# A change to a kernel

A Trainium2 kernel in raw Bass. Each change is traced through the code before it is run; then its result is given, and at the end why.

## The inputs

The reference program's inputs, by name, type and shape:

~~~text
L0_attn_x: float32 [2, 1024, 256]
L0_attn_W_qkv: float32 [768, 256]
L0_attn_b_qkv: float32 [768]
L0_attn_W_out: float32 [256, 256]
L0_attn_b_out: float32 [256]
L0_ffn_gate_w: float32 [16, 256]
L0_ffn_expert_up_w: float32 [16, 352, 256]
L0_ffn_expert_down_w: float32 [16, 256, 176]
L0_ffn_shared_up_w: float32 [704, 256]
L0_ffn_shared_down_w: float32 [256, 352]
L0_c: float32 [2, 256]
L0_wmod: float32 [256, 1536]
~~~

## The kernel

This version passes the check below. Parts that the changes do not touch are left out, as marked.

~~~python
from contextlib import ExitStack
import concourse.bass as bass
from concourse import mybir
F32 = mybir.dt.float32
F32R = mybir.dt.float32r
BF16 = mybir.dt.bfloat16
F16 = mybir.dt.float16
I32 = mybir.dt.int32
U32 = mybir.dt.uint32
ALU = mybir.AluOpType
ACT = mybir.ActivationFunctionType
AX = mybir.AxisListType
P = 128
B, S, H = 2, 1024, 256
NH, HD = 16, 16
T = B * S
KH = H // P
NT = T // P
CH = 512
NC = T // CH
TPC = CH // P
HG = 4
NG = NH // HG
NIT = B * NG
KT = S // P
EPS = 1e-5
SCALE = float(HD) ** -0.5
# ... lines 28 to 46 left out
NB = T * TOPK // P + NE - 1
# ... lines 48 to 50 left out
STR = T + P
SPARE = NB - T * TOPK // P
XROWS = NE * STR + SPARE * P
ZROWS = T * TOPK + (NE + SPARE) * P
# ... lines 55 to 60 left out
NROW = 4
PART_RUNS = ((0, 3, 0, 0), (3, 2, 0, 1), (5, 1, 0, 2))
NPR = sum(n for _, n, _, _ in PART_RUNS) * HD
NAUG = NPR + 3
STAGE_DMAS = S // CH * 2 * len(PART_RUNS)
# ... lines 66 to 73 left out
STEPS = [(qc, kt) for qc in range(S // CH) for kt in range(TPC * (qc + 1))]
# ... lines 75 to 81 left out
def on_diagonal(s):
    qc, kt = STEPS[s]
    return kt >= TPC * qc
# ... lines 85 to 89 left out
def interleave():
    unit_cost = [w + 200 for _, _, _, w in ROWS for _ in range(HG)]
    head_cost = [CH - max(0, kt - TPC * qc) * P + EXTRA for qc, kt in STEPS for _ in range(HG)]
# ... lines 93 to 202 left out
def bank_uses():
    use, count = {}, {"t": 0, 0: 0, 1: 0, 2: 0}
    def book(piece, bank):
        use[piece] = (bank, count[bank])
        count[bank] += 1
    def work(piece, early):
# ... lines 209 to 211 left out
        book(piece, "t" if early else piece[2] if fixed is None else fixed)
# ... lines 213 to 246 left out
MIN_NEEDED = T * TOPK // P
# ... lines 248 to 254 left out
assert DIAG_FROM >= T // P + 2
SP_LOAD, SP_AHEAD = 4, 6
SEL_DONE, POS_DONE, ROUTE_STEPS, TOT_STEPS, COUNT_STEPS, N_FCONST, PADS_MADE = 24, 26, 30, 13, 4, 11, 5
def program(nc, x, wqk, bqk, wv, bv, wout, bout, cT, wmod, wgate, wsh, wexp, qkd, modrows, hTd, xd, padd, zd, wd, out):
    with ExitStack() as ctx:
        def sem(name):
            return ctx.enter_context(nc.semaphore(name))
# ... lines 262 to 264 left out
            def put(self, name, shape, dt):
                t = nc.alloc_sbuf_tensor_at(name, shape, dt, offset=self.at)
                size = {BF16: 2, F16: 2}.get(dt, 4)
                for n in shape[1:]:
                    size *= n
                self.at += -(-size // 32) * 32
                assert self.at <= self.end, (name, self.at - self.end)
                return t
        KEEP, ROWSZ, ATT, OUTSZ, EARLY = 18560, 7168, 110592, 28672, 47872
# ... lines 274 to 290 left out
        Wo = rows.put("Wo", [P, KH, H], F32)
        Bo = rows.put("Bo", [P, H], F32)
# ... lines 293 to 309 left out
        Vall = att.put("Vall", [P, NIT, KT, HG, 32], F32)
        Qs, Ks, Vst = {}, {}, {}
        for i in (2, 0, 1):
            Qs[i] = att.put(f"Qs{i}", [P, S // CH, HG, CH], BF16)
            Ks[i] = att.put(f"Ks{i}", [P, HG, S], BF16)
            Vst[i] = att.put(f"Vst{i}", [P, KT, HG * 32], F32)
        Pr = [att.put(f"Pr{i}", [P, 2, CH], F32) for i in range(4)]
        outs = Area(att0 + ATT, OUTSZ)
        AP = outs.put("AP", [P, 2, 3, 4, CH], BF16)
        PT = [AP[:, i] for i in range(2)]
        A = AP[:, :, :, :, :].rearrange("p i a m c -> p (i a m c)").bitcast(F32)[:, 0:NIT * CH].rearrange(
            "p (q t n d) -> p q t n d", n=NIT, q=S // CH, t=TPC)
        Hx1 = nc.alloc_sbuf_tensor_at("Hx1", [P, TPC, ROWW], F32, offset=att0 + ATT + NIT * CH * 4)
        assert NIT * CH * 4 + TPC * ROWW * 4 <= 2 * 3 * 4 * CH * 2
        OT = [outs.put(f"OT{i}", [P, CH], F32) for i in range(2)]
        early0 = att0 + ATT + OUTSZ
        early = Area(early0, EARLY)
        hh = [early.put(f"hh{i}", [P, KH, CH], F32R) for i in range(2)]
        hl = [early.put(f"hl{i}", [P, KH, CH], F32R) for i in range(2)]
        Rq = [early.put(f"Rq{i}", [P, CH], F32) for i in range(2)]
        Wqkh, Wqkl = (early.put(n, [P, KH, 2 * H], F32R) for n in ("Wqkh", "Wqkl"))
# ... lines 331 to 337 stand in the diff
        raw = Qs[2][:, :, :, :].rearrange("p a j c -> p (a j c)").bitcast(F32)
        Wqk = raw[:, 0:KH * 2 * H].rearrange("p (k n) -> p k n", k=KH)
        Wv = raw[:, KH * 2 * H:KH * 3 * H].rearrange("p (k n) -> p k n", k=KH)
        MCOL = NROW * KH * B
        MC = raw[:, KH * 3 * H:KH * 3 * H + MCOL]
        MCg = [raw[:, KH * 3 * H + (1 + i) * MCOL:KH * 3 * H + (1 + i) * MCOL + MCOL // 2].rearrange(
            "p (m b) -> p m b", b=B) for i in range(3)]
        MCT = raw[0:MCOL, KH * 3 * H + 4 * MCOL:KH * 3 * H + 4 * MCOL + P]
        xn = [Pr[i][:, :, :].rearrange("p a (t h) -> p (a t) h", h=H) for i in range(2)]
        Fq = [Pr[2 + m // 2][:, m % 2, :] for m in range(4)]
        W = nc.alloc_sbuf_tensor_at("W", [P, NW, EW], F32R, offset=att0)
        Wraw = [nc.alloc_sbuf_tensor_at(f"Wraw{k}", [P, RAW], F32, offset=att0 + (k * EW + HIW) * 4) for k in range(NW)]
        Wsh = W[:, 0:NSH, :].rearrange("p a n -> p (a n)")
        Wshraw = [nc.alloc_sbuf_tensor_at(f"Wshraw{i}", [P, SHALF], F32, offset=att0 + (SHW + i * SHALF) * 4) for i in range(NSH)]
# ... lines 352 to 421 left out
        allb = [ctx.enter_context(nc.psum_tensor(f"bank{i}", [P, CH], F32))[:, :] for i in range(8)]
        mbank, ebank, pvb, tb = allb[0:RING], allb[RING:2 * RING], allb[6], allb[7]
        wbank = {"t": tb, 0: allb[0], 1: allb[1], 2: allb[6]}
        xbank, ubank, abank, ybank = allb[3], allb[4:6], allb[6], allb[7]
        s_up, s_out = (allb[4:6], allb[2:4]), allb[6:8]
# ... lines 427 to 430 left out
        v_in = sem("v_in")
        w_in = sem("w_in")
        ident_done = sem("ident_done")
        const_done = sem("const_done")
        negc_exp = sem("negc_exp")
        silu_c = sem("silu_c")
        mod_ps = sem("mod_ps")
        mod_read = sem("mod_read")
        modrow_step = sem("modrow_step")
# ... lines 440 to 448 left out
        wsplit_lo = sem("wsplit_lo")
# ... lines 450 to 457 left out
        v_ps = sem("v_ps")
        v_read = sem("v_read")
# ... lines 460 to 540 left out
        ONES_MADE = 6
        N_CONST = ONES_MADE + 16 * SLOTS
# ... lines 543 to 583 left out
        def sums_of(i, first, n):
            if PE_PAIRS[i] == LAST_PAIR:
                return allb[i + first][:, 0:H].unsqueeze(1)
            return allb[i][:, first * H:(first + n) * H].rearrange("p (t h) -> p t h", h=H)
        def gate_of(k):
            return GBr[:, 2 * k // (NT // B), :].unsqueeze(1).broadcast_to([P, 2, H])
# ... lines 590 to 599 left out
        def wide(ap, n):
            return ap.unsqueeze(3).broadcast_to([P, TPC, ap.shape[2], n])
        def each(ap, n):
            return ap.unsqueeze(2).broadcast_to([P, TPC, n])
        def other(ap, n):
            return ap.unsqueeze(2).broadcast_to([P, TPC, n, ap.shape[2]])
# ... lines 606 to 615 left out
                    eng.wait_ge(parts_out[i], 16 * 4 * PART_DMAS * B)
        def attention(body):
            for n in range(-1, NIT):
                body(n, lambda d=0, n=n: ((n + d) % SLOTS, (n + d) // SLOTS), n < 1, n == NIT - 1)
        @block.sync
        def _(sp):
            def load_x(c):
                sp.dma_start(X[:, c * TPC:(c + 1) * TPC, :],
                             x[c * CH:(c + 1) * CH, :].rearrange("(t p) h -> p t h", p=P)).then_inc(x_in[c], 16)
            load_x(0)
            sp.dma_start(cS[:, :, :], cT).then_inc(c_in, 16)
            sp.dma_start(Wm[:, :, 0:2 * H], wmod[:, :, 0:2 * H]).then_inc(mod_in, 16)
            sp.dma_start(Wqk, wqk).then_inc(qk_in, 16)
# ... lines 629 to 635 stand in the diff
            sp.dma_start(Wo[:, :, :], wout).then_inc(w_in, 16)
            sp.dma_start(Bo[:, :], bout.rearrange("(a n) -> a n", a=1).broadcast_to([P, H])).then_inc(w_in, 16)
            def write_parts(c):
                for i in range(4):
                    write_tile(c, i)
            def write_tile(c, i):
                b, half, m = c // (S // CH), c % (S // CH), M_ORDER[i]
                sp.wait_ge(parts_done[b], 4 * half + i + 1)
                for u in range(PART_DMAS):
                    sp.dma_start(qkd[m // KH, b, (m % KH) * PART_DMAS + u, :, :, half * CH:(half + 1) * CH].rearrange("i r s -> r i s"),
                                 PT[c % 2][u * HG * HD:(u + 1) * HG * HD, :, m, :]).then_inc(parts_out[c % 2], 16)
            def stage_half(n, slot, half):
                q, k = (qkd[t, n // NG, n % NG].rearrange("i (d j) s -> (i d) j s", j=HG) for t in range(2))
                cols = slice(half * CH, (half + 1) * CH)
                for first, count, qi, ki in PART_RUNS:
                    sp.dma_start(Qs[slot][first * HD:(first + count) * HD, half, :, :],
                                 q[qi * HD:(qi + count) * HD, :, cols]).then_inc(staged[slot], 16)
                    sp.dma_start(Ks[slot][first * HD:(first + count) * HD, :, cols],
                                 k[ki * HD:(ki + count) * HD, :, cols]).then_inc(staged[slot], 16)
            def stage(n, slot):
                for half in range(S // CH):
                    stage_half(n, slot, half)
            def stage_values(n, slot):
                sp.dma_start(Vst[slot][:, :, :],
                             Vall[:, n:n + 1, :, :, :].rearrange("p a k j d -> p (a k) (j d)")).then_inc(staged_v[slot], 16)
# ... lines 661 to 672 left out
            def keep_pads():
                sp.wait_ge(pad_made, PADS_MADE)
                zeros = PADZ[:, :].unsqueeze(1)
                sp.dma_start(padd.rearrange("e p w -> p e w")[:, :, 0:H],
                             zeros.broadcast_to([P, NE, H])).then_inc(pad_kept, 16)
                sp.dma_start(padd.rearrange("e p w -> p e w")[:, :, H:ROWW], PADM[:, 0:NE, :]).then_inc(pad_kept, 16)
                spare = xd[NE * STR:XROWS, :].rearrange("(e p) w -> p e w", p=P)
                sp.dma_start(spare[:, :, 0:H], zeros.broadcast_to([P, SPARE, H])).then_inc(pad_kept, 16)
# ... lines 681 to 723 left out
            def body(n, at, first, last):
                if n == -1:
                    sp.wait_ge(const_done, ONES_MADE)
                    for i in range(SLOTS):
                        first = 0 if i else 1
                        sp.dma_start(Ks[i][NPR:NAUG, first:HG, :],
                                     Ks[0][NPR:NAUG, 0:1, :].broadcast_to([NAUG - NPR, HG - first, S])).then_inc(const_done, 16)
                    write_tile(0, 0)
                    write_tile(0, 1)
                    sp.wait_ge(parts_out[0], 16 * 2 * PART_DMAS)
                    stage_half(0, 0, 0)
                    write_tile(0, 2)
                    write_tile(0, 3)
                    write_tile(1, 0)
                    write_tile(1, 1)
                    sp.wait_ge(parts_out[1], 16 * 2 * PART_DMAS)
                    sp.wait_ge(staged[0], 16 * STAGE_DMAS // 2)
                    stage_half(0, 0, 1)
                    write_tile(1, 2)
                    write_tile(1, 3)
                    stage(1, 1)
                    sp.wait_ge(v_read, 2 * (S // CH))
# ... lines 746 to 752 stand in the diff
                    sp.dma_start(gate[:, :, :], modrows[:, 3 * H:4 * H].rearrange(
                        "(a b) h -> a b h", a=1).broadcast_to([P, B, H])).then_inc(modrow_out, 16)
                    sp.wait_ge(bank_read["t"], USE[("max", 0, 0)][1] + 1)
                    aug(sp, 0, 0)
                    write_parts(3)
                    for i in range(2):
                        sp.wait_ge(parts_out[i], 16 * 4 * PART_DMAS * B)
                    sp.wait_ge(v_read, 2 * NC)
                    sp.dma_start(Wg[:, :, :], wgate).then_inc(wg_in, 16)
                    for i, dst in enumerate((SBr, CBr, GBr)):
                        sp.dma_start(dst[:, :, :], modrows[:, i * H:(i + 1) * H].rearrange(
                            "(a b) h -> a b h", a=1).broadcast_to([P, B, H])).then_inc(modrow_in, 16)
                    return
# ... lines 766 to 855 left out
        def _(pool):
# ... lines 857 to 859 left out
                                    base=0, pattern=[[-1, P]], channel_multiplier=1).then_inc(ident_done, 1)
            nc.gpsimd.memset(mask[:, :], 0.0).then_inc(const_done, 1)
            nc.gpsimd.memset(Vall[:, :, :, :, HD:HD + 1], 1.0).then_inc(const_done, 1)
            nc.gpsimd.memset(Vall[:, :, :, :, HD + 1:32], 0.0).then_inc(const_done, 1)
            pool.wait_ge(ident_done, 2)
            nc.gpsimd.tensor_copy(identb[:, :], ident[:, :]).then_inc(const_done, 1)
            pool.wait_ge(const_done, 4)
            nc.gpsimd.affine_select(out=mask[:, :], in_=mask[:, :], compare_op=ALU.is_ge, fill=NEG,
                                    base=0, pattern=[[-1, P]], channel_multiplier=1).then_inc(const_done, 1)
            pool.wait_ge(const_done, 5)
            pool.wait_ge(xn_ready, TPC)
            nc.gpsimd.memset(Ks[0][NPR:P, 0, :].bitcast(F32), TWO_ONES).then_inc(const_done, 1)
            pool.wait_ge(const_done, ONES_MADE)
            pool.wait_ge(wsplit_hi, 1)
# ... lines 874 to 879 stand in the diff
                if k < tiles:
                    c, i, m = S // CH + k // 4, k % 4, M_ORDER[k % 4]
                    pool.wait_ge(qk_read, 2 * k + 2)
                    if k >= 2:
                        pool.wait_ge(parts_done[1], k - 1)
                    nc.gpsimd.tensor_tensor(Rq[k % 2][:, :], Fq[m], PT[c % 2][:, part_at(m, 0), m, :],
                                            ALU.subtract).then_inc(rest_done, 1)
                if k:
                    c, m = S // CH + (k - 1) // 4, M_ORDER[(k - 1) % 4]
                    pool.wait_ge(round_done, k)
                    nc.gpsimd.tensor_tensor(PT[c % 2][:, part_at(m, 2), m, :], Rq[(k - 1) % 2][:, :], PT[c % 2][:, part_at(m, 1), m, :],
                                            ALU.subtract).then_inc(parts_done[1], 1)
            def setup():
                pool.wait_ge(mp_step, 9 + 4)
                pool.wait_ge(modrow_out, 32)
                pool.wait_ge(w_in, 16 * W_DMAS)
                for b in range(B):
                    nc.gpsimd.tensor_tensor(gbias[:, b, :], gate[:, b, :], Bo[:, :], ALU.mult).then_inc(xb_ready, 1)
                pool.wait_ge(v_read, 2 * NC)
                pool.wait_ge(parts_done[B - 1], 4 * (S // CH))
                for b in range(B):
                    for k in range(KH):
                        nc.gpsimd.tensor_tensor(Wog[:, b, k, :], Wo[:, k, :], gate[:, b, :], ALU.mult).then_inc(wog_done, 1)
            def add_bias(i):
# ... lines 904 to 909 left out
                nc.gpsimd.tensor_tensor(t, t, gbias[:, b, :].unsqueeze(1).broadcast_to([P, 2, H]),
# ... lines 911 to 935 left out
            def make_pads():
# ... lines 937 to 942 left out
                nc.gpsimd.iota(PADM[:, :, TOPK:TOPK + 1], pattern=[[P, NE + SPARE], [0, 1]], base=T * TOPK,
# ... lines 944 to 951 left out
            def make_rows(c, t):
                n, b = c * TPC + t, c // (S // CH)
# ... lines 954 to 1032 left out
        def _(act):
# ... lines 1034 to 1041 left out
            nc.scalar.activation(Wqkh[:, :, :], Wqk, ACT.Copy).then_inc(wsplit_hi, 1)
            def hT_evict(c, k):
                b = c // (S // CH)
# ... lines 1045 to 1050 left out
                if c == NC - 1 and k == 0:
                    act.wait_ge(hT_ready, 2 * KH * c + 2)
                if c < NC - 1:
                    nc.scalar.activation(OT[k][:, :], allb[k], ACT.Identity,
                                         scale=modT[:, 2 + k, b:b + 1], bias=modT[:, k, b:b + 1]).then_inc(hT_ready, 1)
                if c >= 2:
                    act.wait_ge(v_ps, 2 * (c - 1))
                nc.scalar.activation(hh[c % 2][:, k, :], allb[k], ACT.Identity,
                                     scale=modT[:, 2 + k, b:b + 1], bias=modT[:, k, b:b + 1]).then_inc(hT_ready, 1)
            def round_tile(c, i):
                dst, src = PT[c % 2][:, part_at(M_ORDER[i], 1), M_ORDER[i], :], Rq[i % 2][:, :]
                if c < S // CH:
                    act.wait_ge(split_step, 4 * c + i + 1)
                    nc.scalar.activation(dst, src, ACT.Copy).then_inc(qk_high, 1)
# ... lines 1065 to 1070 stand in the diff
            act.wait_ge(v_in, 32)
            nc.scalar.activation(Wvh[:, :, :], Wv, ACT.Copy).then_inc(wsplit_hi, 1)
            for c in range(NC):
                for i, m in enumerate(M_ORDER):
                    n = 4 * c + i
                    bank = allb[QK_RING + n % QK_RING]
                    act.wait_ge(qk_ps, n + 1)
                    if c >= 2:
                        if c > 2:
                            act.wait_ge(parts_done[1], 4 * (c - 3) + i + 1)
                        nc.scalar.activation(Fq[m], bank, ACT.Identity, bias=Bqk[:, m:m + 1]).then_inc(qk_read, 1)
                        act.wait_ge(parts_out[c % 2], 16 * 4 * PART_DMAS)
                        nc.scalar.activation(PT[c % 2][:, part_at(m, 0), m, :], bank, ACT.Identity,
                                             bias=Bqk[:, m:m + 1]).then_inc(qk_read, 1)
                    else:
                        nc.scalar.activation(PT[c % 2][:, part_at(m, 0), m, :], bank, ACT.Identity,
                                             bias=Bqk[:, m:m + 1]).then_inc(qk_high, 1)
                    if i == 1 and c == NC - 2:
                        hT_evict(c + 1, 1)
                        hT_evict(c + 1, 0)
                    if i:
                        round_tile(c, i - 1)
                    elif c > 2:
                        round_tile(c - 1, 3)
                    if i == 3 and c < S // CH:
                        round_tile(c, i)
                    if i == c + 2 and c + 2 < NC:
                        root_first(c + 2)
                        if c + 2 == NC - 1:
                            act.wait_ge(silu_c, 3)
# ... lines 1101 to 1106 stand in the diff
                    act.wait_ge(oT_ps, o - 1)
                nc.scalar.activation(OT[qc][:, :], pvb, ACT.Copy).then_inc(ot_ready, 1)
            def copy_out(c, k):
                act.wait_ge(aT_ps, KH * c + k + 1)
                nc.scalar.activation(AT[:, k, :], bank_of(("ta", c, k)), ACT.Copy).then_inc(read_of(("ta", c, k)), 1)
            def copy_rows(c, k):
                act.wait_ge(x2T_ps, KH * c + k + 1)
                if c:
                    act.wait_ge(logit_ps, c)
                    act.wait_ge(hT_out[c - 1], 32)
                nc.scalar.activation(hv[:, k, :], bank_of(("h", c, k)), ACT.Copy).then_inc(read_of(("h", c, k)), 1)
            def exponential(c):
                was_read(act, ("lg", c))
                nc.scalar.activation(rt["exp"][:, :, :], rt["logit"][:, :, :], ACT.Exp).then_inc(rexp_done, 1)
            def high_words(k):
                act.wait_ge(w_raw[k], 16)
                if k < NSH:
                    nc.scalar.activation(Wsh[:, k * SHALF:(k + 1) * SHALF], Wshraw[k][:, :], ACT.Copy).then_inc(w_hi, 1)
                    return
                nc.scalar.activation(W[:, PLACE[k], 0:HIW], Wraw[PLACE[k]][:, 0:HIW], ACT.Copy).then_inc(w_hi, 1)
# ... lines 1127 to 1131 left out
                nc.scalar.activation(Dr[k % 2][P // 2:P, :], raw[P // 2:P, HIW:RAW], ACT.Copy)
                nc.scalar.activation(raw[0:P // 2, HIW:RAW].bitcast(F32R), raw[0:P // 2, HIW:RAW], ACT.Copy).then_inc(w_tail, 1)
            def rows_high(c):
# ... lines 1135 to 1139 left out
                nc.scalar.activation(XH[c % 2][:, :, :], SX[c % 2][:, :, :], ACT.Copy).then_inc(sx_high, 1)
            def work(piece):
                what = piece[0]
                if what == "ta":
                    copy_out(piece[1], piece[2])
                if what == "h":
                    copy_rows(piece[1], piece[2])
                if what == "exp":
                    exponential(piece[1])
                if what == "hi":
                    high_words(piece[1])
                if what == "xh":
                    rows_high(piece[1])
                if what == "pads":
                    pad_experts(act, mybir.EngineType.Activation, piece[1], piece[2])
# ... lines 1155 to 1160 stand in the diff
                    qc, kt = STEPS[s]
                    w = CH - (max(0, kt - TPC * qc)) * P
                    for j in range(HG):
                        p = HG * s + j
                        act.wait_ge(e_ps, n * HEADS + (p + 1))
                        if j == 0 and not (n == 0 and s < 2):
                            act.wait_ge(pv_done, n * NS + (s - 1))
                        nc.scalar.activation(Pr[(2 * s + j // 2) % 4][:, j % 2, 0:w], ebank[p % RING][:, 0:w],
                                             ACT.Exp, scale=SCALE).then_inc(exp_done, EXP)
                        if j == 1:
                            for piece in LATE_ACT.get((n, s), ()):
                                work(piece)
                    if s == 0 and n:
# ... lines 1174 to 1186 left out
            def s_round(c, f):
# ... lines 1188 to 1191 left out
                nc.scalar.activation(s_ah[i % AHR][0:n, :], s_act[i % 2][0:n, :], ACT.Copy).then_inc(s_high, 1)
# ... lines 1193 to 1199 left out
            def turn_high(u):
# ... lines 1201 to 1203 left out
                nc.scalar.activation(xh[u % 2][:, :], xbank[:, 0:H], ACT.Copy).then_inc(xh_done, 1)
# ... lines 1205 to 1209 left out
            def act_high(u):
# ... lines 1211 to 1213 left out
                nc.scalar.activation(ah[u % 2][:, :], abank[:, 0:2 * P], ACT.Copy).then_inc(ah_done, 1)
            def copy_block(u):
# ... lines 1216 to 1220 left out
                nc.scalar.activation(Y[u % YRING], ybank[:, 0:H], ACT.Copy).then_inc(y_read, 1)
# ... lines 1222 to 1249 left out
        def _(dve):
# ... lines 1251 to 1283 left out
            dve.wait_ge(mod_ps, 1)
            nc.vector.tensor_copy(modT[:, 0:2, :], allb[7][:, 0:4].rearrange("p (m b) -> p m b", b=B)).then_inc(mod_read, 1)
            nc.vector.tensor_scalar(modT[:, 2:4, :], allb[7][:, 4:8].rearrange("p (m b) -> p m b", b=B),
# ... lines 1287 to 1292 left out
                normalise_tokens(c, xn[c % 2])
            for k in range(KH):
                low_part(dve, nc.vector, 0, k)
            def rest_tile(c, i):
                m, k = M_ORDER[i], 4 * c + i
                dve.wait_ge(qk_high, 8 * c + HIGH_AT[i])
                if k >= 2:
                    dve.wait_ge(parts_done[0], k - 1)
                nc.vector.scalar_tensor_tensor(out=Rq[i % 2][:, :], in0=allb[QK_RING + k % QK_RING], scalar=Bqk[:, m:m + 1],
                                               in1=PT[c % 2][:, part_at(m, 0), m, :], op0=ALU.add,
                                               op1=ALU.subtract).then_inc(split_step, 1)
            def low_tile(c, i):
                m, k = M_ORDER[i], 4 * c + i
                dve.wait_ge(qk_high, 8 * c + ROUND_AT[i])
                nc.vector.tensor_tensor(PT[c % 2][:, part_at(m, 2), m, :], Rq[i % 2][:, :], PT[c % 2][:, part_at(m, 1), m, :],
                                        ALU.subtract).then_inc(parts_done[0], 1)
            def row_columns():
                dve.wait_ge(mod_ps, 2)
                ps = allb[2][:, 0:MCOL].rearrange("p (m b) -> p m b", b=B)
                dst = MC.rearrange("p (b m) -> p m b", b=B)
                one, two, four = KH, 2 * KH, 4 * KH
                nc.vector.tensor_copy(dst[:, 0:one], ps[:, 0:one]).then_inc(modrow_step, 1)
                nc.vector.tensor_scalar(dst[:, one:two], ps[:, one:two], 1.0, None, ALU.add).then_inc(modrow_step, 1)
                nc.vector.tensor_scalar(MCg[0], ps[:, two:four], 0.0, 2.0, ALU.is_ge, ALU.mult).then_inc(modrow_step, 1)
                nc.vector.tensor_scalar(MCg[1], ps[:, two:four], -1.0, 0.25, ALU.mult, ALU.max).then_inc(modrow_step, 1)
                dve.wait_ge(modrow_step, 4)
                nc.vector.tensor_tensor(MCg[2], ps[:, two:four], MCg[1], ALU.max).then_inc(modrow_step, 1)
                dve.wait_ge(modrow_step, 5)
# ... lines 1321 to 1339 stand in the diff
                if k:
                    dve.wait_ge(hT_ready, 2 * KH * (NC - 1) + 2)
                nc.vector.tensor_scalar(OT[k][:, :], allb[k], modT[:, 2 + k, b:b + 1], modT[:, k, b:b + 1],
                                        ALU.mult, ALU.add).then_inc(hT_ready, 1)
            normalise_chunk(1)
            first_statistics(2)
            rest_tile(0, 0)
            for i in range(1, 4):
                rest_tile(0, i)
                low_tile(0, i - 1)
                if i < 3:
# ... lines 1351 to 1359 stand in the diff
            rest_tile(1, 2)
            low_tile(1, 1)
            low_part(dve, nc.vector, 2, 1)
            rest_tile(1, 3)
            low_tile(1, 2)
# ... lines 1365 to 1373 stand in the diff
                if half:
                    dve.wait_ge(m_red, n * UNITS + UNITS)
                    nc.vector.tensor_tensor(src, src, mxB[:, :, :], ALU.max).then_inc(mp_step, 1)
                    dve.wait_ge(mp_step, k + 1)
                    k = k + 1
                else:
                    dve.wait_ge(m_red, n * UNITS + TPC * HG)
                v = src.rearrange("p i j -> p j i")
                if n or half:
                    dve.wait_ge(mp_step, k)
                nc.vector.tensor_scalar(MP[:, 0], v, -1.0, None, ALU.mult).then_inc(mp_step, 1)
                dve.wait_ge(mp_step, k + 1)
                nc.vector.scalar_tensor_tensor(out=mr[:, :, :], in0=v, scalar=-1.0, in1=MP[:, 0],
                                               op0=ALU.mult, op1=ALU.subtract).then_inc(mp_step, 1)
# ... lines 1388 to 1396 left out
            def normalise(o):
# ... lines 1398 to 1403 left out
                nc.vector.reciprocal(R[:, :, :], ps[:, :, :, HD]).then_inc(rec_done, 1)
                dve.wait_ge(rec_done, o + 1)
                dst = A[:, qc, :, n:n + 1, :].rearrange("p t a (j d) -> p (t a) j d", j=HG)
                nc.vector.tensor_tensor(dst, ps[:, :, :, 0:HD], R[:, :, :].unsqueeze(3).broadcast_to([P, TPC, HG, HD]),
# ... lines 1408 to 1426 left out
            def make_rows(c, t):
                n, b = c * TPC + t, c // (S // CH)
# ... lines 1429 to 1437 left out
            def soften(c):
# ... lines 1439 to 1446 left out
                nc.vector.tensor_tensor(rt["logit"][:, :, :], logits, rt["max"][:, :].unsqueeze(2).broadcast_to([P, TPC, NE]),
                                        ALU.subtract).then_inc(read_of(("lg", c)), 1)
            def route(c, lo, hi):
# ... lines 1450 to 1471 left out
                step(tt, r["geq"], r["geq"], lowg[:, :, :].unsqueeze(1).broadcast_to([P, TPC, NGR, NGR]), ALU.mult)
# ... lines 1473 to 1485 left out
                step(tt, hot[:, :, :, :], iota16[:, :].unsqueeze(1).unsqueeze(1).broadcast_to([P, TPC, TOPK, NE]),
                     EF.unsqueeze(3).broadcast_to([P, TPC, TOPK, NE]), ALU.is_equal)
# ... lines 1488 to 1506 left out
            def totals():
# ... lines 1508 to 1520 left out
                tt(pv, nblk[:, :].unsqueeze(1).broadcast_to([P, NE, NE]), lowincl[:, :, :], ALU.mult).then_inc(tot_step, 1)
# ... lines 1522 to 1588 left out
                if what == "tab":
                    block_tables()
                if what == "lo":
                    low_words(dve, nc.vector, piece[1])
                if what == "xl":
                    rows_low(piece[1])
            def body(n, at, first, last):
                if n == -1:
                    for k in range(KH):
                        full_row(k)
                    dve.wait_ge(hT_ready, 2 * KH * NC)
                    for k in range(KH):
                        low_part(dve, nc.vector, NC - 1, k)
                    turned_rows()
# ... lines 1603 to 1609 stand in the diff
                        row_maximum(0, u)
                        if u == DIAG_UNITS + 2 * KH * PER_QK3 - 1:
                            max_copy(0, 0, None)
# ... lines 1613 to 1619 stand in the diff
                    max_copy(n, 1, at(-1))
                    for s in range(NS):
                        if s == 3:
                            normalise(n * 2 - 1)
                        if s == LAST_OUT:
                            normalise(n * 2)
                        for piece in LATE_DVE.get((n, s), ()):
                            work(piece)
                    return
                for what, i in ORDER:
                    if what == "unit":
                        row_maximum(n + 1, i)
                        for piece in UNIT_DVE.get((n, i), ()):
# ... lines 1633 to 1656 left out
            def s_add(c, i):
# ... lines 1658 to 1663 left out
                nc.vector.tensor_tensor(y, s_out[i].rearrange("p (t h) -> p t h", t=2), GBr[:, c // (S // CH), :].unsqueeze(1)
                                        .broadcast_to([P, 2, H]), ALU.mult).then_inc(s_gated, 1)
# ... lines 1666 to 1739 left out
            for k in range(NT // 2):
                if k in DVE_PAIRS:
                    add_pair(DVE_PAIRS.index(k), k)
                if k in PE_PAIRS and k != LAST_PAIR:
                    finish(PE_PAIRS.index(k), 0, 2)
            for first in range(2):
                finish(PE_PAIRS.index(LAST_PAIR), first, 1)
        @block.tensor
        def _(pe):
            def modulation(ms, bank):
                for n, m in enumerate(ms):
                    for k in range(KH):
                        ins = nc.tensor.matmul(bank[:, n * B:(n + 1) * B], Wm[:, k, m * P:(m + 1) * P],
                                               cS[:, k, :], start=(k == 0), stop=(k == KH - 1))
                ins.then_inc(mod_ps, 1)
            def turn_columns():
                pe.wait_ge(modrow_step, 6)
                nc.tensor.transpose(allb[2][0:MCOL, 0:P], MC, ident[:, :]).then_inc(mod_ps, 1)
            def turn_max_waits(n, half):
                pe.wait_ge(mp_step, n * 9 + (9 if half else 4))
                before(pe, ("max", n, half))
            def turn_max():
                nc.tensor.transpose(tb.bitcast(BF16)[0:3 * HG * TPC, 0:P],
                                    MP[:, :, :, :].rearrange("p a j i -> p (a j i)"), identb[:, :]).then_inc(mpT_ps, 1)
            def unread_products(n):
                for _ in range(n):
                    nc.tensor.matmul(allb[QK_RING], Wqkh[:, 0, 0:P], Wqkh[:, 0, :], start=True, stop=True)
            def turn(c):
                for k in range(KH):
                    n = KH * c + k
                    pe.wait_ge(xn_ready, TPC * (c + 1))
                    if n >= KH:
                        pe.wait_ge(hT_ready, 2 * (n - KH + 1))
                    for t in range(TPC):
                        ins = nc.tensor.transpose(allb[k][:, t * P:(t + 1) * P], xn[c % 2][:, t, k * P:(k + 1) * P], ident[:, :])
# ... lines 1775 to 1788 left out
            modulation(range(4), allb[7])
# ... lines 1790 to 1793 left out
            for c in range(NC):
                pe.wait_ge(hT_low, KH * (c + 1))
                if c == 0:
                    pe.wait_ge(wsplit_lo, 1)
                if c == NC - 1:
                    pe.wait_ge(staged[0], 16 * STAGE_DMAS)
                for i, m in enumerate(M_ORDER):
                    n = 4 * c + i
                    if n >= QK_RING:
                        if n - QK_RING < 4 * (S // CH):
                            pe.wait_ge(split_step, n - QK_RING + 1)
                        else:
                            pe.wait_ge(qk_read, 2 * (n - QK_RING - 4 * (S // CH) + 1))
                    for k in range(KH):
                        for a, (w, h) in enumerate(((Wqkh, hh), (Wqkh, hl), (Wqkl, hh))):
                            ins = nc.tensor.matmul(allb[QK_RING + n % QK_RING], w[:, k, m * P:(m + 1) * P],
# ... lines 1810 to 1820 left out
                    if i == 1 and c == NC - 1:
                        pe.wait_ge(v_read, 2 * c)
                        turn_max_waits(0, 0)
                        turn_max()
                if c == 0:
                    pe.wait_ge(wsplit_lo, 2)
                    pe.wait_ge(mod_read, 2)
                for v in range(2):
                    if c:
                        pe.wait_ge(v_read, 2 * (c - 1) + v + 1)
                    if c == NC - 1 and v == 1:
                        pe.wait_ge(bank_read["t"], USE[("max", 0, 0)][1] + 1)
                    for u in range(2):
                        t0 = (2 * v + u) * P
                        for k in range(KH):
                            for a, (h, w) in enumerate(((hh, Wvh), (hl, Wvh), (hh, Wvl))):
                                ins = nc.tensor.matmul(allb[6 + v][:, u * H:(u + 1) * H], h[c % 2][:, k, t0:t0 + P],
                                                       w[:, k, :], start=(k == 0 and a == 0),
                                                       stop=(k == KH - 1 and a == 2))
                        if u == 1:
                            ins.then_inc(v_ps, 1)
# ... lines 1842 to 1848 stand in the diff
                                score_unit(0, 0, PER_V2 * (2 * v + u) + w)
                        if c == NC - 1:
                            for w in range(PER_V3):
                                score_unit(0, 0, UNITS - PER_V3 * (TPC - 2 * v - u) + w)
# ... lines 1853 to 1858 stand in the diff
                for t in range(TPC):
                    ins = nc.tensor.transpose(tb[:, t * P:(t + 1) * P], OT[o % 2][:, t * P:(t + 1) * P], ident[:, :])
                ins.then_inc(oT_ps, 1)
            def products(n, slot, s):
                qc, kt = STEPS[s]
                q0 = max(0, kt - TPC * qc) * P
                w = CH - q0
                if on_diagonal(s):
                    pe.wait_ge(masked, n * NMASK + masked_before(s + 1))
                else:
                    pe.wait_ge(exp_done, n * (EXP * HEADS) + EXP * HG * (s + 1))
                if kt == 0 and (n or qc):
                    pe.wait_ge(ot_ready, n * 2 + qc)
                for j in range(HG):
                    ins = nc.tensor.matmul(pvb[32 * j:32 * j + 32, q0:CH], Vst[slot][:, kt, 32 * j:32 * j + 32],
                                           Pr[(2 * s + j // 2) % 4][:, j % 2, 0:w],
                                           start=(kt == 0), stop=(kt == TPC * (qc + 1) - 1), skip_group_check=True)
                ins.then_inc(pv_done, 1)
            def scores(n, slot, turn, p):
                s, j = p // HG, p % HG
                qc, kt = STEPS[s]
                q0 = max(0, kt - TPC * qc) * P
                if kt == 0 and j == 0:
# ... lines 1882 to 1884 left out
                nc.tensor.matmul(ebank[p % RING][:, 0:CH - q0], Ks[slot][0:NAUG, j, kt * P:(kt + 1) * P],
                                 Qs[slot][0:NAUG, qc, j, q0:CH], start=True, stop=True).then_inc(e_ps, 1)
            def turn_attention(c, k):
                b, qc = c // (S // CH), c % (S // CH)
                before(pe, ("ta", c, k))
                was_read(pe, ("out", 2 * (b * NG + NG - 1) + qc))
                if c:
                    pe.wait_ge(y1_ps, 2 * c)
                for t in range(TPC):
                    src = A[:, qc, t, b * NG + 2 * k:b * NG + 2 * k + 2, :].rearrange("p g d -> p (g d)")
                    ins = nc.tensor.transpose(bank_of(("ta", c, k))[:, t * P:(t + 1) * P], src, ident[:, :])
                ins.then_inc(aT_ps, 1)
            def project(c, i):
# ... lines 1898 to 1902 left out
                for u in range(2):
                    t = 2 * i + u
                    for k in range(KH):
                        ins = nc.tensor.matmul(bank_of(("pj", c, i))[:, u * H:(u + 1) * H], AT[:, k, t * P:(t + 1) * P],
                                               Wog[:, c // (S // CH), k, :], start=(k == 0), stop=(k == KH - 1))
# ... lines 1908 to 1928 left out
            def count_earlier(c):
# ... lines 1930 to 1936 left out
                for n in range(c * TPC + TPC - 1):
                    first = max(0, n + 1 - c * TPC)
                    ins = nc.tensor.matmul(
                        bank[:, first * NE:TPC * NE].rearrange("p (t e) -> p t e", e=NE), ones[:, :],
                        SEL[:, n, :].unsqueeze(1).broadcast_to([P, TPC - first, NE]), start=False,
# ... lines 1942 to 1972 left out
            def body(n, at, first, last):
                if n == -1:
                    pe.wait_ge(qk_read, 2 * 4 * (NC - S // CH))
# ... lines 1976 to 1982 left out
                for what, i in ORDER:
# ... lines 1984 to 1987 left out
                    if what == "products":
                        if n == 0 and i == 0:
                            pe.wait_ge(v_read, 2 * NC)
# ... lines 1991 to 2065 left out
            def idle_products(s):
# ... lines 2067 to 2069 left out
                else:
                    was_read(pe, ("cnt",))
                    to = allb[0]
# ... lines 2073 to 2148 left out
def kernel(**inputs):
    import numpy as np
    import concourse.bacc as bacc
    from concourse.bass_utils import run_bass_kernel_spmd as run
    def kmajor(w):
        w = np.asarray(w).T
        return np.ascontiguousarray(w.reshape(w.shape[0] // 128, 128, w.shape[1]).transpose(1, 0, 2))
    nc = bacc.Bacc("TRN2", target_bir_lowering=False, num_devices=1)
    wqkv = np.asarray(inputs["L0_attn_W_qkv"])
    bqkv = np.asarray(inputs["L0_attn_b_qkv"])
    columns = np.arange(2 * H).reshape(2, NG, HG, HD).transpose(0, 1, 3, 2).ravel()
    arrays = {
        "x": np.asarray(inputs["L0_attn_x"]).reshape(T, H),
# ... lines 2162 to 2168 stand in the diff
        "wmod": kmajor(np.asarray(inputs["L0_wmod"]).T),
    }
    up, down = np.asarray(inputs["L0_ffn_expert_up_w"]), np.asarray(inputs["L0_ffn_expert_down_w"])
    sup, sdown = np.asarray(inputs["L0_ffn_shared_up_w"]), np.asarray(inputs["L0_ffn_shared_down_w"])
    def item(upw, downw):
        u = kmajor(upw).reshape(128, UPW)
        d = downw.T
        tail = np.zeros((128, H), d.dtype)
        tail[0:TAIL] = d[128:]
        tail[64:64 + TAIL] = d[128:]
        return np.concatenate([u, d[:128], tail], axis=1)
    arrays["wgate"] = kmajor(inputs["L0_ffn_gate_w"])
    sdown_rows = np.zeros((FC * P, H), sdown.dtype)
    sdown_rows[:SI] = sdown.T
    arrays["wsh"] = np.concatenate([kmajor(sup).reshape(128, KH * SUP),
                                    sdown_rows.reshape(FC, 128, H).transpose(1, 0, 2).reshape(128, FC * H)], axis=1)
# ... lines 2185 to 2190 left out
    args.append(nc.dram_tensor("qk_parts", (2, B, NG, N_PARTS, HD * HG, S), BF16, kind="Internal").ap())
# ... lines 2192 to 2197 left out
    args.append(nc.dram_tensor("out", (T, H), F32, kind="ExternalOutput").ap())
    program(nc, *args)
    r = run(nc, [maps], core_ids=[0])
    return r.results[0]["out"].reshape(B, S, H)
~~~

## The check

Each version is built for the chip and then run in the instruction-level simulator with its race detector on. The run must end, and the outputs must be finite and agree with the reference within bounds. A version can fail by a data race, a semaphore race, a deadlock, NaN or inf, wrong values, a read of memory that it has not written, or a refusal by the build. The simulator fills memory that was never written with NaN and refuses most reads of bytes that still belong to an earlier tile. The race detector takes semaphore waits and drains, with what follows from them, as order. Queue order serves between TensorE's matmuls and transposes, except in the row-tile case below; on another engine it does not order a compute instruction's write after an earlier compute instruction's read, whatever the distance. It also counts as data races, when nothing orders them, two engines on one PSUM bank and 32-partition quadrant, reads included; two matmuls from different row tiles of one tiling mode into one bank and quadrant; and two Pool instructions in which different Q7 cores both read or both write the same 16 partitions, the cores being counted from each operand's start partition. A wait on an engine's compute instruction covers its earlier compute instructions. Most reads of SBUF or PSUM bytes last written under another tensor's name are refused, padding included.

## Change 1, to the kernel above

~~~diff
--- before.py
+++ after.py
@@ -331,7 +331,8 @@
         Wvh, Wvl = (early.put(n, [P, KH, H], F32R) for n in ("Wvh", "Wvl"))
         Wm = early.put("Wm", [P, KH, 6 * H], F32)
         Bqk = early.put("Bqk", [P, 4], F32)
-        Bv = early.put("Bv", [P, H], F32)
+        Bvb = early.put("Bvb", [P, KH, P], F32)
+        Bvc = early.put("Bvc", [P, KH], F32)
         stats = early.put("stats", [P, NT, 6], F32)
         mv = early.put("mv", [P, NT, 2], F32)
         vare, rvar, rstd = (early.put(n, [P, NT], F32) for n in ("vare", "rvar", "rstd"))
@@ -629,7 +630,7 @@
             sp.dma_start(Bqk[:, :], bqk).then_inc(qk_in, 16)
             load_x(1)
             sp.dma_start(Wv, wv).then_inc(v_in, 16)
-            sp.dma_start(Bv[:, :], bv.rearrange("(a n) -> a n", a=1).broadcast_to([P, H])).then_inc(v_in, 16)
+            sp.dma_start(Bvc[:, :], bv).then_inc(v_in, 16)
             for c in range(2, NC):
                 load_x(c)
             sp.dma_start(Wm[:, :, 2 * H:6 * H], wmod[:, :, 2 * H:6 * H]).then_inc(w_in, 16)
@@ -746,7 +747,7 @@
                     sp.wait_ge(const_done, N_CONST)
                     for s in range(SLOTS - 1):
                         stage_values(s, s)
-                    sp.wait_ge(modrow_step, 7)
+                    sp.wait_ge(modrow_step, 8)
                     sp.dma_start(modrows.rearrange("b (m p) -> (b m) p", p=P), MCT).then_inc(modrow_out, 16)
                     write_parts(2)
                     sp.wait_ge(modrow_out, 16)
@@ -874,6 +875,7 @@
             nc.gpsimd.tensor_tensor(Wqkl[:, :, :], Wqk, Wqkh[:, :, :].bitcast(F32), ALU.subtract).then_inc(wsplit_lo, 1)
             pool.wait_ge(wsplit_hi, 2)
             nc.gpsimd.tensor_tensor(Wvl[:, :, :], Wv, Wvh[:, :, :].bitcast(F32), ALU.subtract).then_inc(wsplit_lo, 1)
+            nc.gpsimd.tensor_copy(Bvb[:, :, :], Bvc[:, :].unsqueeze(2).broadcast_to([P, KH, P])).then_inc(wsplit_lo, 1)
             pool.wait_ge(parts_done[0], 4 * (S // CH))
             tiles = 4 * (NC - S // CH)
             for k in range(tiles + 1):
@@ -1065,6 +1067,16 @@
                 else:
                     act.wait_ge(rest_done, 4 * (c - S // CH) + i + 1)
                     nc.scalar.activation(dst, src, ACT.Copy).then_inc(round_done, 1)
+            def copy_values(c, v):
+                act.wait_ge(v_ps, 2 * c + v + 1)
+                if c == 0 and v == 0:
+                    act.wait_ge(const_done, ONES_MADE)
+                b, kt = c // (S // CH), (c % (S // CH)) * TPC + 2 * v
+                for u in range(2):
+                    ins = nc.scalar.activation(
+                        Vall[:, b * NG:(b + 1) * NG, kt + u, :, 0:HD],
+                        allb[6 + v][:, u * H:(u + 1) * H].rearrange("p (g j d) -> p g j d", g=NG, j=HG), ACT.Copy)
+                ins.then_inc(v_read, 1)
             hT_evict(0, 0)
             hT_evict(0, 1)
             root_first(1)
@@ -1101,6 +1113,9 @@
                             nc.scalar.activation(cE[:, 0], cE[:, 2], ACT.Exp, scale=-1.0)
                     if i in (1, 2) and c + 1 < NC - 1:
                         hT_evict(c + 1, i - 1)
+                if c < NC - 1:
+                    for v in range(2):
+                        copy_values(c, v)
             def evict(o, qc):
                 act.wait_ge(pv_done, (o - qc) * (NS // 2) + (TPC if qc == 0 else NS))
                 if o >= 2:
@@ -1155,6 +1170,8 @@
             def body(n, at, first, last):
                 if n == -1:
                     round_tile(NC - 1, 3)
+                    for v in range(2):
+                        copy_values(NC - 1, v)
                     act.wait_ge(parts_done[B - 1], 4 * (S // CH))
                     return
                 for s in range(NS):
@@ -1321,19 +1338,11 @@
                 nc.vector.scalar_tensor_tensor(out=dst[:, two:four], in0=MCg[0], scalar=-1.0, in1=MCg[2],
                                                op0=ALU.add, op1=ALU.mult).then_inc(modrow_step, 1)
             def turned_rows():
+                dve.wait_ge(mod_ps, 4)
+                nc.vector.tensor_copy(MCT, allb[2][0:MCOL, 0:P]).then_inc(modrow_step, 1)
+            def output_bias():
                 dve.wait_ge(mod_ps, 3)
-                nc.vector.tensor_copy(MCT, allb[2][0:MCOL, 0:P]).then_inc(modrow_step, 1)
-            def add_value_bias(c, v):
-                dve.wait_ge(v_ps, 2 * c + v + 1)
-                if c == 0 and v == 0:
-                    dve.wait_ge(v_in, 32)
-                b, kt = c // (S // CH), (c % (S // CH)) * TPC + 2 * v
-                for u in range(2):
-                    ins = nc.vector.tensor_tensor(
-                        Vall[:, b * NG:(b + 1) * NG, kt + u, :, 0:HD],
-                        allb[6 + v][:, u * H:(u + 1) * H].rearrange("p (g j d) -> p g j d", g=NG, j=HG),
-                        Bv[:, :].rearrange("p (g j d) -> p g j d", g=NG, j=HG), ALU.add)
-                ins.then_inc(v_read, 1)
+                nc.vector.tensor_tensor(Bo[:, :], Bo[:, :], allb[2][:, H:2 * H], ALU.add).then_inc(modrow_step, 1)
             def full_row(k):
                 b, n = B - 1, KH * (NC - 1) + k
                 dve.wait_ge(xnT_ps, n + 1)
@@ -1351,9 +1360,7 @@
                     low_part(dve, nc.vector, 1, i - 1)
             normalise_chunk(2)
             low_tile(0, 3)
-            add_value_bias(0, 0)
             rest_tile(1, 0)
-            add_value_bias(0, 1)
             rest_tile(1, 1)
             low_tile(1, 0)
             low_part(dve, nc.vector, 2, 0)
@@ -1365,9 +1372,8 @@
             first_statistics(3)
             low_tile(1, 3)
             normalise_chunk(3)
-            for v in range(2):
-                add_value_bias(1, v)
             row_columns()
+            output_bias()
             def max_parts(n, half):
                 k = n * 9 + 4 * half
                 src = mxA[:, half * TPC:(half + 1) * TPC, :]
@@ -1603,7 +1609,6 @@
                     for v in range(2):
                         for u in range(v * DIAG_UNITS // 2, (v + 1) * DIAG_UNITS // 2):
                             row_maximum(0, u)
-                        add_value_bias(2, v)
                     max_parts(0, 0)
                     last_v = UNITS - TPC * PER_V3
                     for u in range(DIAG_UNITS, last_v):
@@ -1613,7 +1618,6 @@
                     for v in range(2):
                         for u in range(last_v + 2 * PER_V3 * v, last_v + 2 * PER_V3 * (v + 1)):
                             row_maximum(0, u)
-                        add_value_bias(NC - 1, v)
                     return
                 max_parts(n, 1)
                 if last:
@@ -1842,7 +1846,7 @@
                         if c == 2:
                             if v == 0 and u == 0:
                                 pe.wait_ge(hT_ready, 2 * KH * NC)
-                                pe.wait_ge(modrow_step, 7)
+                                pe.wait_ge(modrow_step, 8)
                                 pe.wait_ge(const_done, N_CONST)
                                 pe.wait_ge(staged[0], 16 * STAGE_DMAS // 2)
                             for w in range(PER_V2):
@@ -1853,6 +1857,10 @@
                 if c == 1:
                     pe.wait_ge(w_in, 16 * W_DMAS)
                     modulation(ROW_BLOCKS, allb[2])
+                    pe.wait_ge(wsplit_lo, 3)
+                    for k in range(KH):
+                        ins = nc.tensor.matmul(allb[2][:, H:2 * H], Bvb[:, k, :], Wo[:, k, :], start=(k == 0), stop=(k == KH - 1))
+                    ins.then_inc(mod_ps, 1)
             def turn_out(o):
                 pe.wait_ge(ot_ready, o + 1)
                 before(pe, ("out", o))
@@ -2162,7 +2170,7 @@
         "wqk": kmajor(wqkv[columns]),
         "bqk": bqkv[columns].reshape(4, 128).T,
         "wv": kmajor(wqkv[2 * H:]),
-        "bv": bqkv[2 * H:],
+        "bv": bqkv[2 * H:].reshape(KH, 128).T,
         "wout": kmajor(inputs["L0_attn_W_out"]),
         "bout": np.asarray(inputs["L0_attn_b_out"]),
         "cT": kmajor(inputs["L0_c"]),
~~~

### Trace

1. Hunks in order.
 - `Bv` becomes `Bvb` [P,2,128] and `Bvc` [P,2], F32, in `early`.
 - SP loads `Bvc` from `bv` under `v_in`.
 - SP's `modrow_step` wait goes from 7 to 8.
 - Pool: a `tensor_copy` Bvc->Bvb, `wsplit_lo` +1.
 - ACT: `copy_values(c, v)`, banks 6/7 to `Vall`, `v_read` +1; called at the end of c = 0..2 and in `body(-1)` for c = 3.
 - DVE: `turned_rows` waits `mod_ps` 4; `add_value_bias` goes; `output_bias` waits `mod_ps` 3, reads `allb[2][:, H:2*H]`, updates `Bo`, `modrow_step` +1; called after `row_columns`.
 - PE: wait `modrow_step` 8; after `modulation(ROW_BLOCKS, allb[2])` come a wait `wsplit_lo` 3 and two matmuls into `allb[2][:, H:2*H]`, `mod_ps` +1.
 - Host: `bv` reshaped to [128,2].

2. Space in `early`, limit 47872. hh, hl: 4 x 4096 = 16384. Rq: 4096, 20480. Wqkh, Wqkl: 8192, 28672. Wvh, Wvl: 4096, 32768. Wm: 12288, 45056. Bqk: 32, 45088. Bvb: 1024, 46112. Bvc: 32, 46144. stats 384, mv 128, three of 64: 46848. It fits.

3. Is the algebra right? `Wo[p,k,n]` = W_out[n, 128k+p] by `kmajor`, and `Bvc[p,k]` = bv[128k+p]. The matmul with `Bvb[:, k, :]` as stationary operand gives every row m the sum over k,p of bv * Wo, which is W_out bv. Attention weights are normalised by column HD of ones, so a constant value bias passes through as bv. `Wog` and `gbias` both carry the gate. `Bo` + W_out bv is the right total, and the values agree.

4. First writer and first read of the new names. `Bvc` is DMAed under `v_in`. ACT waits `v_in` 32 before its second `wsplit_hi`, and Pool waits `wsplit_hi` 2 before the copy, so the load is covered. Pool touches only SBUF. `Bvb` is read after `wsplit_lo` 3, and all three increments are Pool's, in order. `Wo` and `Bo` arrive under `w_in`, which PE waits for before the modulation; DVE inherits that through `mod_ps` 3. Pool's `gbias` reads `Bo` after `modrow_out` 32, and those DMAs come after SP's `modrow_step` 8. Closed.

5. Counts of `modrow_step`. `row_columns` gives six: copy, scalar add, MCg[0], MCg[1], MCg[2], final product. `output_bias` is the seventh and `turned_rows` the eighth. SP and PE wait for 8, which agrees. Counts of `mod_ps`: range(4) gives 1, ROW_BLOCKS 2, the bias product 3, `turn_columns` 4. `turned_rows` waits for 4, which agrees.

6. ACT value copies. For c=0, v=0: `v_ps` 1, then `const_done` 6, which covers Pool's `Vall` memsets. The writes go to columns 0:HD only. PE for c=1 waits `v_read` 1 and 2; for c=3 `v_read` 5 and 6. The last copies bring `v_read` to 8 = 2*NC, which SP, Pool and PE await. The source is F32 PSUM and the destination F32 SBUF, legal on ACT. The removed waits were `v_ps` and `v_in` 32 for `Bv`; the former is carried by ACT and the latter has no more use on DVE.

7. Can ACT's new place block? At the end of c=0 it waits for `v_ps` 2, whose PE side needs the splits and `mod_read` 2. By then ACT has issued both `wsplit_hi` splits and the evictions of chunk 1. For c=2, PE's value matmuls mix with `score_unit`, served by DVE, which awaits `hT_ready` 2*KH*NC; ACT gave its chunk 3 share at i=1 of c=2, ahead of `copy_values(2, 0)`. No cycle appears in the printed lines.

8. Bank 2, first question: what orders the new matmuls with `row_columns`? PE's sequence at c=1 is `modulation(ROW_BLOCKS, allb[2])`, `mod_ps` = 2, `pe.wait_ge(wsplit_lo, 3)`, then two matmuls with 256 columns each into `allb[2][:, H:2*H]`, all 128 partitions. DVE runs `dve.wait_ge(mod_ps, 2)` and then reads `ps = allb[2][:, 0:MCOL]` in the copy, the scalar ops, and the MCg[0], MCg[1] and MCg[2] steps. Columns 0:16 and 256:512 are disjoint, yet both lie in the 2 KiB of bank 2 and in all four quadrants. The Trainium skill's PSUM page states that a TensorE write and a VectorE read of one bank and quadrant collide even at disjoint columns.

9. Could `wsplit_lo` 3 carry order from DVE? Pool's third increment follows `wsplit_hi` 2, `const_done` 6 and `xn_ready` TPC, the first chunk's tokens. None stems from `row_columns`, which runs after `normalise_chunk(3)`. PE has no `modrow_step` wait between the modulation and the product. In the other direction DVE waits for 2, not 3, before its reads. Waiting for 3 in `output_bias` comes after those reads. So neither side is ordered: the matmuls and five DVE reads are concurrent as far as waits go. The finding stands.

10. Bank 2, second question: `output_bias` against `turn_columns`. The latter waits `modrow_step` 6 and transposes into `allb[2][0:MCOL, 0:P]`. `output_bias` reads bank 2, partitions 0 to 127, before increment 7. Value 6 exists before that read ends, so the transpose and the read overlap in quadrant 0 with no printed wait between them. The call site of `turn_columns` is left out, so this one is possible only. Before the change the last bank 2 reader was covered by 6.

11. Weighing. Space, values, names and counts close. The collision in steps 8 and 9 depends on no hidden line: the product directly follows the modulation on PE, and DVE's wait of 2 is printed. The race detector, which counts bank and quadrant pairs, should report the bias matmul against the `row_columns` read on any schedule. Step 10 is a second fault of the same kind. The forecast is a data race on PSUM bank 2.

Verdict before the run: it fails with a data race (chance of passing: 4 in 100).

### Result

The version failed with a data race.

~~~text
PsumBankConflict: PSUM bank conflict (core 0): DVE READ(bank2) and the earlier PE WRITE(bank2) both use PSUM bank 2, partitions 0-31, and nothing orders them: the earlier instruction is PE instruction #158 and engine DVE is only synchronized with PE instructions through #156.
Prior Instruction I-8111 :  PE Matmult out=[dt.float32@bank2_set+256:[[512, 128], [1, 256]]] in=[dt.float32@Wo_64_set+256:[[512, 128], [1, 256]], dt.float32@Bvb_111_set+128:[[256, 128], [1, 128]]] start_tensor_calc=False stop_tensor_calc=True tile_size=(128, 128) tile_position=(0, 0)  update:S[mod_ps]++1
Current Instruction I-5303 : DVE TensorCopy wait:S[mod_ps]>=2 out=[dt.float32@Qs2_82_set+1536:[[2048, 128], [1, 2], [8, 2]]] in=[dt.float32@bank2_set:[[512, 128], [1, 4]]]  update:S[modrow_step]++1
~~~

## Trying a fix

Steps 8 and 9 found it: PE #158, the `mod_ps` 3 matmul, writes bank 2 while the `row_columns` copy, after `mod_ps` 2, covers only #156. `row_columns` needs 3, `turn_columns` needs 7 (step 10), and bank 7's half-1 transpose likely lost its order after ACT's last `v_read`.

~~~diff
--- before.py
+++ after.py
@@ -1325,5 +1325,5 @@
                                         ALU.subtract).then_inc(parts_done[0], 1)
             def row_columns():
-                dve.wait_ge(mod_ps, 2)
+                dve.wait_ge(mod_ps, 3)
                 ps = allb[2][:, 0:MCOL].rearrange("p (m b) -> p m b", b=B)
                 dst = MC.rearrange("p (b m) -> p m b", b=B)
@@ -1758,7 +1758,9 @@
                 ins.then_inc(mod_ps, 1)
             def turn_columns():
-                pe.wait_ge(modrow_step, 6)
+                pe.wait_ge(modrow_step, 7)
                 nc.tensor.transpose(allb[2][0:MCOL, 0:P], MC, ident[:, :]).then_inc(mod_ps, 1)
             def turn_max_waits(n, half):
+                if n == 0 and half:
+                    pe.wait_ge(v_read, 2 * NC)
                 pe.wait_ge(mp_step, n * 9 + (9 if half else 4))
                 before(pe, ("max", n, half))
~~~

All DVE reads of bank 2 now follow the bias matmuls, and the transpose follows `output_bias`. Neither producer waits for its new consumer, so no cycle appears, and no count changes. The `v_read` 8 wait puts the half-1 transpose after ACT's bank 7 reads. The remaining risk is an ordering that DVE's removed value copies gave to left-out lines. Chance of passing: 80 in 100.

The patched version passed the check.

The run confirms that the patched version passes the simulator's check; it was not run on a chip. Waiting for `mod_ps` 3 cures the reported pair and gives up the overlap of `row_columns` with the bias matmuls. No hunk ran alone. The bank 7 hunk guesses at left-out lines, as its "likely" says, and no message named that pair, so the `v_read` wait may be more order than needed. The change's own parts stay.

## Why change 1 failed

The deciding rule, in the check's text and on the Trainium skill's PSUM page, goes by bank and 32-partition quadrant, not by address. In the original, the printed TensorE write to bank 2 that follows count 2, the transpose in `turn_columns`, waited for `modrow_step` 6, which covered all five `ps` reads.

On a chip, by the PSUM page, such an overlap raises `PSUM_COLLISION` and can return wrong data, so a chip is exposed too (not run).

The trace in hindsight. Steps 8 and 9 decided it, and both hold: the bank and quadrant overlap, and the absence of order from `wsplit_lo`. Step 10 was a possible second fault, since the call site of `turn_columns` is left out; the failing run does not report it, and the patched version closes it with the wait for 7. The pass of the patched version also bears out, for the simulator, that nothing deadlocks (step 7), that the values agree (step 3) and that the tiles fit (step 2).

To carry over. When a matmul is added to free columns of a PSUM bank that another engine reads or writes, check that a wait orders it, one way or the other, with each of those accesses in its quadrants. Check each new access by another engine in the same way against the TensorE writes before and after it.
